# Pacing of the Pool queue's accumulating residual DMAs in phase 2: a small compute instruction with its own semaphore in place of a wait on the preparation semaphore

A Trainium2 kernel in raw Bass, reviewed for correctness before it was run.

## The reference

~~~python
import numpy as np
import jax
import jax.numpy as jnp
def _softmax(x, axis=-1):
    return jax.nn.softmax(x, axis=axis)
def _gelu(x):
    return jax.nn.gelu(x, approximate=True)
def _silu(x):
    return jax.nn.silu(x)
def _sigmoid(x):
    return jax.nn.sigmoid(x)
def _layernorm(x, axis=-1, eps=1e-05):
    m = jnp.mean(x, axis=axis, keepdims=True)
    v = jnp.var(x, axis=axis, keepdims=True)
    return (x - m) / jnp.sqrt(v + eps)
def _scatter_add(tgt, idx, src, axis=0):
    return tgt.at[idx].add(src)
def _segment_sum(src, seg, n):
    return jax.ops.segment_sum(src, seg, n)
kernel_name = 'mk_metaformer_d1_conv_nchw256_r2_1e14a9'
def setup_inputs(seed: int=0):
    np.random.seed(seed)
    _w = jnp.asarray
    def _rec_inputs():
        import jax
        import jax.numpy as jnp
        _gk = jax.random.key(seed)
        x = -0.0002091 + 1 * jax.random.normal(jax.random.fold_in(_gk, 1), (32, 128, 56, 56), jnp.float32)
        return x
    x = _rec_inputs()
    def _L0_conv_setup():
        import jax, jax.numpy as jnp
        import numpy as np
        EPS = 1e-05
        @jax.custom_vjp
        def sign_a(x):
            return jnp.sign(x)
        def _sign_a_fwd(x):
            return (jnp.sign(x), x)
        def _sign_a_bwd(x, g):
            return (g * (jnp.abs(x) <= 1.0).astype(g.dtype),)
        sign_a.defvjp(_sign_a_fwd, _sign_a_bwd)
        @jax.custom_vjp
        def sign_w(x):
            return jnp.sign(x)
        def _sign_w_fwd(x):
            return (jnp.sign(x), None)
        def _sign_w_bwd(_, g):
            return (g,)
        sign_w.defvjp(_sign_w_fwd, _sign_w_bwd)
        def quant_weight_W2(w):
            wc = jnp.clip(w - jnp.mean(w, axis=1, keepdims=True), -1.0, 1.0)
            alpha = jnp.mean(jnp.abs(wc), axis=(1, 2, 3), keepdims=True)
            return sign_w(wc) * alpha
        key = jax.random.key(seed)
        kx, kw, kb, kg, kbt = jax.random.split(key, 5)
        x = jax.random.normal(kx, (32, 128, 56, 56), jnp.float32)
        w = jax.random.normal(kw, (128, 128, 3, 3), jnp.float32) * 0.05
        b = jax.random.normal(kb, (128,), jnp.float32) * 0.01
        gamma = 1.0 + 0.1 * jax.random.normal(kg, (128,), jnp.float32)
        beta = 0.1 * jax.random.normal(kbt, (128,), jnp.float32)
        return {'x': x, 'w': w, 'b': b, 'gamma': gamma, 'beta': beta}
    _L0_conv_all = _L0_conv_setup()
    _L0_conv_in = {k: v for k, v in _L0_conv_all.items() if k in ('w', 'b', 'gamma', 'beta')}
    del _L0_conv_all
    def _L0_ffn_setup():
        import jax, jax.numpy as jnp
        import numpy as np
        B, S, D = (8, 2048, 128)
        H = 4 * D
        CAPACITY = 0.5
        key = jax.random.key(seed)
        ks = jax.random.split(key, 6)
        x = jax.random.normal(ks[0], (B, S, D), dtype=jnp.float32)
        attention_mask = jnp.zeros((B, 1, 1, S), dtype=jnp.float32)
        wr = jax.random.normal(ks[1], (D, 1), dtype=jnp.float32) * 0.02
        br = jnp.zeros((1,), dtype=jnp.float32)
        w1 = jax.random.normal(ks[2], (D, H), dtype=jnp.float32) * 0.02
        b1 = jnp.zeros((H,), dtype=jnp.float32)
        w2 = jax.random.normal(ks[3], (H, D), dtype=jnp.float32) * 0.02
        b2 = jnp.zeros((D,), dtype=jnp.float32)
        return {'x': x, 'attention_mask': attention_mask, 'wr': wr, 'br': br, 'w1': w1, 'b1': b1, 'w2': w2, 'b2': b2}
    _L0_ffn_all = _L0_ffn_setup()
    _L0_ffn_in = {k: v for k, v in _L0_ffn_all.items() if k in ('attention_mask', 'wr', 'br', 'w1', 'b1', 'w2', 'b2')}
    del _L0_ffn_all
    return {'x': x, 'L0_conv_w': _L0_conv_in['w'], 'L0_conv_b': _L0_conv_in['b'], 'L0_conv_gamma': _L0_conv_in['gamma'], 'L0_conv_beta': _L0_conv_in['beta'], 'L0_ffn_attention_mask': _L0_ffn_in['attention_mask'], 'L0_ffn_wr': _L0_ffn_in['wr'], 'L0_ffn_br': _L0_ffn_in['br'], 'L0_ffn_w1': _L0_ffn_in['w1'], 'L0_ffn_b1': _L0_ffn_in['b1'], 'L0_ffn_w2': _L0_ffn_in['w2'], 'L0_ffn_b2': _L0_ffn_in['b2']}
def reference(x, L0_conv_w, L0_conv_b, L0_conv_gamma, L0_conv_beta, L0_ffn_attention_mask, L0_ffn_wr, L0_ffn_br, L0_ffn_w1, L0_ffn_b1, L0_ffn_w2, L0_ffn_b2):
    import jax
    import jax.numpy as jnp
    def _L0_conv_ref(x, w, b, gamma, beta):
        import jax, jax.numpy as jnp
        import numpy as np
        EPS = 1e-05
        @jax.custom_vjp
        def sign_a(x):
            return jnp.sign(x)
        def _sign_a_fwd(x):
            return (jnp.sign(x), x)
        def _sign_a_bwd(x, g):
            return (g * (jnp.abs(x) <= 1.0).astype(g.dtype),)
        sign_a.defvjp(_sign_a_fwd, _sign_a_bwd)
        @jax.custom_vjp
        def sign_w(x):
            return jnp.sign(x)
        def _sign_w_fwd(x):
            return (jnp.sign(x), None)
        def _sign_w_bwd(_, g):
            return (g,)
        sign_w.defvjp(_sign_w_fwd, _sign_w_bwd)
        def quant_weight_W2(w):
            wc = jnp.clip(w - jnp.mean(w, axis=1, keepdims=True), -1.0, 1.0)
            alpha = jnp.mean(jnp.abs(wc), axis=(1, 2, 3), keepdims=True)
            return sign_w(wc) * alpha
        xa = sign_a(x)
        wq = quant_weight_W2(w)
        y = jax.lax.conv_general_dilated(xa, wq, window_strides=(1, 1), padding=[(1, 1), (1, 1)], dimension_numbers=('NCHW', 'OIHW', 'NCHW'))
        y = y + b[None, :, None, None]
        mean = jnp.mean(y, axis=(0, 2, 3), keepdims=True)
        var = jnp.var(y, axis=(0, 2, 3), keepdims=True)
        y = (y - mean) * jax.lax.rsqrt(var + EPS)
        y = y * gamma[None, :, None, None] + beta[None, :, None, None]
        return jax.nn.relu(y)
    def _L0_ffn_ref(x, attention_mask, wr, br, w1, b1, w2, b2):
        import jax, jax.numpy as jnp
        import numpy as np
        B, S, D = (8, 2048, 128)
        H = 4 * D
        CAPACITY = 0.5
        b, s, d = x.shape
        weights = (jnp.einsum('bsd,do->bso', x, wr) + br)[..., 0]
        k = max(1, int(CAPACITY * s))
        kk = k - 1 if k > 1 else 1
        _, idx = jax.lax.top_k(weights, k)
        sel_idx = idx[:, :kk]
        sel = jnp.take_along_axis(x, sel_idx[:, :, None], axis=1)
        h = jax.nn.gelu(jnp.einsum('bkd,dh->bkh', sel, w1) + b1)
        y = jnp.einsum('bkh,hd->bkd', h, w2) + b2
        w_sel = jnp.take_along_axis(weights, sel_idx, axis=1)
        y = y * w_sel[..., None]
        batch_idx = jnp.arange(b)[:, None]
        processed = jnp.zeros_like(x).at[batch_idx, sel_idx].set(y)
        return processed + x
    def _gn(v, G=32, eps=1e-05):
        B_, C_, H_, W_ = v.shape
        g = v.reshape(B_, G, C_ // G, H_, W_)
        m = jnp.mean(g, axis=(2, 3, 4), keepdims=True)
        s = jnp.var(g, axis=(2, 3, 4), keepdims=True)
        return ((g - m) / jnp.sqrt(s + eps)).reshape(v.shape)
    def _ln_c(v, eps=1e-06):
        m = jnp.mean(v, axis=1, keepdims=True)
        s = jnp.var(v, axis=1, keepdims=True)
        return (v - m) / jnp.sqrt(s + eps)
    def _ln_t(v, eps=1e-05):
        m = jnp.mean(v, axis=-1, keepdims=True)
        s = jnp.var(v, axis=-1, keepdims=True)
        return (v - m) / jnp.sqrt(s + eps)
    def _to_tokens(v):
        B_, C_, H_, W_ = v.shape
        return v.reshape(B_, C_, H_ * W_).transpose(0, 2, 1)
    def _from_tokens(t, like):
        B_, C_, H_, W_ = like.shape
        return t.transpose(0, 2, 1).reshape(B_, C_, H_, W_)
    x = x + _L0_conv_ref(_ln_c(x), L0_conv_w, L0_conv_b, L0_conv_gamma, L0_conv_beta)
    t = _to_tokens(x)
    t = t + _L0_ffn_ref(_ln_t(t), L0_ffn_attention_mask, L0_ffn_wr, L0_ffn_br, L0_ffn_w1, L0_ffn_b1, L0_ffn_w2, L0_ffn_b2)
    x = _from_tokens(t, x)
    return x
_drawn_inputs = setup_inputs
def setup_inputs(seed=0):
    import zlib
    import numpy as np
    out = dict(_drawn_inputs(seed))
    spreads = {'L0_ffn_b1': (0.0, 0.8), 'L0_ffn_b2': (0.0, 0.8)}
    factors = {'L0_conv_b': 8.0, 'L0_ffn_wr': 8.0, 'L0_ffn_w1': 8.0, 'L0_ffn_w2': 8.0}
    for name, (base, spread) in spreads.items():
        noise = np.random.default_rng([zlib.crc32(name.encode()), seed]).standard_normal(out[name].shape)
        drawn = base * np.exp(spread * noise) if base else spread * noise
        out[name] = jnp.asarray(drawn.astype(out[name].dtype))
    for name, factor in factors.items():
        out[name] = (out[name] * factor).astype(out[name].dtype)
    return out
~~~

## The kernel before

This version passed the check below.

Parts that the change does not touch are left out, as marked.

~~~python
import numpy as np
import concourse.bass as bass
from concourse import mybir
from contextlib import ExitStack
C = 128
SIDE = 56
TOK = SIDE * SIDE
ROWS = 8
T = ROWS * SIDE
NCH = TOK // T
TAPS = 9
PAD = SIDE + 2
TILE = 112
NT = TOK // TILE
TPG = T // TILE
HID = 512
NB = HID // C
TOP = max(1, int(0.5 * TOK)) - 1
HALF = (NCH + 1) // 2
CAND = 16
SUB = C // CAND
SLEN = TOK // SUB
ROUNDS = 8
MR_ROWS, MR_COLS = 98, 32
EPS = 1e-5
PIECES = 3
T_SCALE = 1024.0
W_TOP = 2.0 ** 14
K_ID, K_CEN, K_STRI, K_TRIU, K_ONES, K_CAND, K_CIDX, K_MHALF, K_END = (
    0, 128, 256, 384, 416, 544, 560, 561, 561 + NT)
def constants():
    t = np.zeros((C, K_END), np.float32)
    p, q = np.arange(C)[:, None], np.arange(C)[None, :]
    t[:, K_ID:K_ID + C] = p == q
    t[:, K_CEN:K_CEN + C] = (p == q) - 1.0 / C
    t[:, K_CAND:K_CAND + CAND - 1] = p % CAND == q[:, 1:CAND]
    t[:, K_STRI:K_STRI + C] = p < q
    t[:, K_TRIU:K_TRIU + MR_COLS] = p <= q[:, :MR_COLS]
    t[:, K_ONES:K_ONES + C] = 1.0
    t[:, K_CIDX] = np.arange(C) % CAND
    t[:, K_MHALF:K_END] = -0.5
    return t
POS = 2 * NB * NCH
RELU_AT = [9, 14, 18, 22, 37, 39, 45]
TRANSPOSE_AT = [1, 3, 4, 5, 9, 10, 11]
VAR_AT = 14
STAT_AT = 23
NORM_AT = [31, 39, 47, 54, 63, 71, 76]
BASE_AT = [34, 42, 52, 58, 65, 73, 79]
ROUTER_AT = [15, 16, 17, 20, 21, 23, 27]
COUNT_AT = [35, 39, 42, 46, 50, 53, 58, 61]
MASK_AT = 66
SCAN_AT = 69
OUT_AT = [19, 24, 29, 33, 38, 45, 52]
def block_kernel(nc, consts, x_in, cw_in, cb_in, gamma_in, beta_in, wr_in, br_in, w1_in, b1_in,
                 w2_in, b2_in, out, n_img):
    f32, f32r = mybir.dt.float32, mybir.dt.float32r
    bf16, f16, i32 = mybir.dt.bfloat16, mybir.dt.float16, mybir.dt.int32
    ALU = mybir.AluOpType
    ACT = mybir.ActivationFunctionType
    AX = mybir.AxisListType
    x_v = x_in.rearrange("b c h w -> (b c) (h w)")
    out_v = out.rearrange("b c h w -> (b c) (h w)")
    y_dram = nc.dram_tensor("y_int", [n_img * C, TOK], f16).ap()
    w_dram = nc.dram_tensor("w_row", [n_img, TOK], f32).ap()
    with ExitStack() as ctx:
        def sb(name, shape, dt):
            return ctx.enter_context(nc.sbuf_tensor(name, shape, dt))
        def sem(name):
            return ctx.enter_context(nc.semaphore(name))
        kt = sb("kt", [C, K_END], f32)
        ident = kt[:, K_ID:K_ID + C]
        centre_r = sb("centre_r", [C, C], f32r)
        ones_b = sb("ones_b", [C, C], bf16)
        cwT = sb("cwT", [C, TAPS, C], bf16)
        w1_h = sb("w1_h", [C, HID], f16)
        w1_l = sb("w1_l", [C, HID], f16)
        w1_s = sb("w1_s", [C, HID], f32)
        w2_c = sb("w2_c", [C, NB, C], f32)
        b1c = sb("b1c", [C, NB], f32)
        cols = sb("cols", [C, 8], f32)
        cb_c, gamma_c, beta_c, b2_c, wr_c, br_c = (cols[:, i:i + 1] for i in range(6))
        wsel_h = sb("wsel_h", [C, 2 * C], f16)
        wsel_l = sb("wsel_l", [C, 2 * C], f16)
        wr_s = sb("wr_s", [C, 1], f32)
        norms = sb("norms", [C, 2], f32)
        roots = sb("roots", [C, 2], f32)
        up = sb("up", [C, 2], f32)
        undo = sb("undo", [C, 2], f32)
        sm = sb("sm", [C, 32], f32)
        (bound, abs_sum, bn_ve, bn_r, mean_y, bias_d) = (sm[:, i:i + 1] for i in range(6))
        half = sm[:, 6:8]
        squares = sm[:, 8:10]
        wmean = sm[:, 16:16 + TAPS]
        bn_mv = sm[:, 26:28]
        ident_b = sb("ident_b", [C, C], bf16)
        steps = sb("steps", [C, ROUNDS], f32)
        candc = sb("candc", [C, ROUNDS], f32)
        neg_b = sb("neg_b", [C, 1], f32)
        cand0 = sb("cand0", [C, 1], f32)
        alpha = sb("alpha", [C, 1], f32)
        bn_s = sb("bn_s", [C, 1], f32)
        bn_t = sb("bn_t", [C, 1], f32)
        xb = [sb(f"xb{b}", [C, TOK], f32) for b in range(2)]
        y16 = [sb(f"y16{b}", [C, TOK], f16) for b in range(2)]
        base = [sb(f"base{b}", [C, TOK], f32) for b in range(2)]
        yo = [sb(f"yo{b}", [C, TOK], f32) for b in range(2)]
        th = sb("th", [C, TOK], f16)
        tl = sb("tl", [C, TOK], f16)
        sg = [yo[b][:, 0:PAD * PAD // 2].bitcast(bf16).rearrange("p (r w) -> p r w", w=PAD) for b in range(2)]
        bnst = base[0][:, 0:n_img * NCH * 6].rearrange("p (g s) -> p g s", s=6)
        xh = [sb(f"xh{b}", [C, T], f32r) for b in range(2)]
        xl = [sb(f"xl{b}", [C, T], f32r) for b in range(2)]
        zr = [sb(f"zr{b}", [C, T], f32) for b in range(2)]
        ur = [sb(f"ur{b}", [C, T], f32) for b in range(2)]
        tr = [sb(f"tr{b}", [C, T], f32) for b in range(2)]
        hs = [sb(f"hs{b}", [C, NB, T], f32) for b in range(2)]
        cw, cwc = (o[:, TOK - C * TAPS:TOK] for o in yo)
        cwa = base[1][:, 0:C * TAPS]
        cws = base[1][:, C * TAPS:C * TAPS * 3 // 2].bitcast(bf16).rearrange("o (t i) -> o t i", i=C)
        w1_f = base[1][:, 2 * C * TAPS:2 * C * TAPS + HID]
        rows = sb("rows", [C, TOK], bf16)
        st = sb("st", [TILE, NT, 6], f32)
        stw = sb("stw", [TILE, 6, NT], f32)
        rm = sb("rm", [TILE, 2, NT], f32)
        rms = sb("rms", [NT, PIECES, 2, TILE], bf16)
        rrest = sb("rrest", [NT, 2, TILE], f32)
        wrow = sb("wrow", [NCH, T], f32)
        wse = sb("wse", [C, SLEN], f32)
        junk = sb("junk", [C, SLEN], bf16)
        wk = sb("wk", [MR_ROWS, MR_COLS], f32)
        mk = sb("mk", [MR_ROWS, 8, MR_COLS], f32)
        mks = sb("mks", [MR_ROWS, PIECES, MR_COLS], bf16)
        grest = sb("grest", [MR_ROWS, MR_COLS], f32)
        et = sb("et", [MR_COLS, MR_ROWS], f32)
        srch = sb("srch", [C, 8], f32)
        lo_c, cand_c, rowg_c, rowe_c, off_c, idx_c = (srch[:, i:i + 1] for i in range(6))
        cnt_c = sb("cnt_c", [C, 1], f16)
        cand_sel = sb("cand_sel", [C, CAND - 1], f16)
        reached = sb("reached", [C, CAND - 1], f32)
        ps = ctx.enter_context(nc.psum_tensor("ps", [C, 8, 512], f32))
        H_BANK, Y_BANK, T_BANK, BC0, BC1 = 0, 4, 5, 6, 7
        CEN_BANK, CONV_BANK = 0, 2
        ties_sb = mk[:, 2, :]
        cnt_ps = ps[:, T_BANK, 0:CAND - 1]
        off_ps = ps[0:MR_ROWS, T_BANK, T:T + 1]
        cw_loaded = sem("cw_loaded")
        kt_loaded = sem("kt_loaded")
        x0_begun = sem("x0_begun")
        params_in = sem("params_in")
        prep = sem("prep")
        prep_pool = sem("prep_pool")
        squares_ready = sem("squares_ready")
        squares_summed = sem("squares_summed")
        bound_ready = sem("bound_ready")
        bound_rooted = sem("bound_rooted")
        cw_centred = sem("cw_centred")
        abs_summed = sem("abs_summed")
        cw_signed = sem("cw_signed")
        cw_transposed = sem("cw_transposed")
        tables_ready = sem("tables_ready")
        var_bn_ready = sem("var_bn_ready")
        bn_rooted = sem("bn_rooted")
        cw_ready = sem("cw_ready")
        border_clear = sem("border_clear")
        x_in_s = [sem(f"x_in{b}") for b in range(2)]
        xh_ready = sem("xh_ready")
        split_ready = sem("split_ready")
        centred = sem("centred")
        signed = sem("signed")
        conv_done = sem("conv_done")
        y_copied = sem("y_copied")
        bn_taken = sem("bn_taken")
        y_saved = [sem(f"y_saved{b}") for b in range(2)]
        coef_ready = sem("coef_ready")
        xy_in = [[sem(f"xy_in{b}_{part}") for part in range(2)] for b in range(2)]
        relu_ready = sem("relu_ready")
        x1_ready = [sem(f"x1_ready{i}") for i in range(2)]
        transposed = sem("transposed")
        stats_taken = sem("stats_taken")
        stat_step = sem("stat_step")
        var_ready = sem("var_ready")
        rstd_ready = sem("rstd_ready")
        mr_ready = sem("mr_ready")
        stat_rows = sem("stat_rows")
        rms_h = sem("rms_h")
        rms_ready = sem("rms_ready")
        norm_rows_in = sem("norm_rows_in")
        bc_stats = sem("bc_stats")
        u_ready = sem("u_ready")
        t_ready = sem("t_ready")
        base_ready = sem("base_ready")
        th_ready = sem("th_ready")
        tl_ready = sem("tl_ready")
        w_done = sem("w_done")
        w_taken = sem("w_taken")
        w_saved = sem("w_saved")
        w_search_in = sem("w_search_in")
        w_mask_in = sem("w_mask_in")
        part_counts = sem("part_counts")
        counts_summed = sem("counts_summed")
        search_step = sem("search_step")
        mask_step = sem("mask_step")
        ties_ready = sem("ties_ready")
        ties_t = sem("ties_t")
        ties_copied = sem("ties_copied")
        ties_scanned = sem("ties_scanned")
        gate_ready = sem("gate_ready")
        gate_rows_in = sem("gate_rows_in")
        bc_gate = sem("bc_gate")
        h_done = sem("h_done")
        h_ready = sem("h_ready")
        y_done = sem("y_done")
        y_taken = sem("y_taken")
        gated = sem("gated")
        out_ready = sem("out_ready")
        out_saved = [sem(f"out_saved{b}") for b in range(2)]
        def wait_count(eng, semaphore, value):
            if not (isinstance(value, int) and value <= 0):
                eng.wait_ge(semaphore, value)
        def await_x1(eng, n, b, c):
            wait_count(eng, x1_ready[(b + c) % 2], ((n - b) * NCH // 2 + (b * NCH + c) // 2 + 1) * 16
                       if is_int(n) else (n - b) * NCH * 8 + ((b * NCH + c) // 2 + 1) * 16)
        def pairs(eng, body, first, last, lo, hi):
            for n in range(lo, first):
                body(n, n % 2)
            turns = (last - first) // 2
            with eng.Fori(0, turns) as k:
                body(k * 2 + first, first % 2)
                body(k * 2 + (first + 1), (first + 1) % 2)
            for n in range(first + 2 * turns, hi):
                body(n, n % 2)
        def is_int(n):
            return isinstance(n, int)
        def has(n, low=0, high=n_img):
            return not is_int(n) or low <= n < high
        def cut(t, c, size=T):
            return t[:, c * size:(c + 1) * size]
        LOW_PART_AT = [p + 1 for p in NORM_AT]
        def due(table, shift, n, b, pos):
            steps = [table] if is_int(table) else table
            found = []
            for at, m, mb in ((pos, n + shift, (b + shift) % 2), (pos + POS, n + shift - 1, (b + shift + 1) % 2)):
                if at in steps and has(m):
                    found.append((m, mb, steps.index(at)))
            return found
        def done(table, shift, n, pos):
            steps = [table] if is_int(table) else table
            if is_int(n):
                return sum((m - shift) * POS + p < n * POS + pos for m in range(n_img) for p in steps)
            return (n + shift) * len(steps) + (sum(p < pos for p in steps) - sum(p - POS >= pos for p in steps))
        MASK_STEPS = 9
        PART = (slice(0, HALF * T), slice(HALF * T, TOK))
        P1 = (1, n_img - 1)
        P2 = (3, n_img - 3)
        block = ctx.enter_context(nc.Block())
        @block.sync
        def _(sp):
            sp.dma_start(cw, cw_in.rearrange("o i h w -> o (i h w)")).then_inc(cw_loaded, 16)
            sp.dma_start(xb[0][:, 0:HALF * T], x_v[0:C, 0:HALF * T]).then_inc(x0_begun, 16)
            sp.dma_start(xb[0][:, HALF * T:TOK], x_v[0:C, HALF * T:TOK]).then_inc(x_in_s[0], 16)
            sp.dma_start(xb[1][:, :], x_v[C:2 * C, :]).then_inc(x_in_s[1], 16)
            sp.dma_start(w1_f, w1_in).then_inc(params_in, 16)
            sp.dma_start(w2_c[:, :, :], w2_in.rearrange("(n p) d -> p n d", p=C)).then_inc(params_in, 16)
            for i, p in enumerate((cb_in, gamma_in, beta_in, b2_in)):
                sp.dma_start(cols[:, i:i + 1], p.rearrange("(c a) -> c a", a=1)).then_inc(params_in, 16)
            sp.dma_start(wr_c, wr_in).then_inc(params_in, 16)
            sp.dma_start(br_c, br_in.rearrange("(a n) -> a n", a=1).to_broadcast([C, 1])).then_inc(params_in, 16)
            for j in range(NB):
                sp.dma_start(b1c[:, j:j + 1], b1_in[j * C:(j + 1) * C].rearrange("(c a) -> c a", a=1)
                             ).then_inc(params_in, 16)
            def load_x(n, b, part):
                sp.dma_start(xb[b][:, PART[part]], x_v[bass.ds(n * C, C), PART[part]]).then_inc(xy_in[b][part], 16)
            def load_y(n, b, part):
                sp.dma_start(y16[b][:, PART[part]], y_dram[bass.ds(n * C, C), PART[part]]
                             ).then_inc(xy_in[b][part], 16)
            def phase1(n, b):
                sp.wait_ge(split_ready, (n + 1) * NCH)
                if has(n + 2):
                    sp.dma_start(xb[b][:, :], x_v[bass.ds((n + 2) * C, C), :]).then_inc(x_in_s[b], 16)
                else:
                    for part in range(2):
                        load_x(n + 2 - n_img, b, part)
                sp.wait_ge(y_copied, (n + 1) * NCH)
                sp.dma_start(y_dram[bass.ds(n * C, C), :], y16[b][:, :]).then_inc(y_saved[b], 16)
            pairs(sp, phase1, 1, n_img - 2, 0, n_img)
            for b in range(2):
                sp.wait_ge(y_saved[b], 16 * (n_img // 2))
                sp.wait_ge(bn_taken, (n_img - 1 + b) * NCH)
                for part in range(2):
                    load_y(b, b, part)
            def store(n, b, part):
                sp.wait_ge(out_ready, n * NCH + (HALF, NCH)[part])
                sp.dma_start(out_v[bass.ds(n * C, C), PART[part]], yo[b][:, PART[part]]).then_inc(out_saved[b], 16)
            def phase2(n, b):
                if has(n + 2, 2):
                    sp.wait_ge(base_ready, n * NCH + HALF)
                    load_x(n + 2, b, 0)
                    load_y(n + 2, b, 0)
                if has(n - 1):
                    sp.wait_ge(gate_ready, n)
                    for s in range(PIECES):
                        sp.dma_start(rows[64 + s:65 + s, :].rearrange("a (r t) -> a r t", t=MR_COLS),
                                     mks[:, s, :]).then_inc(gate_rows_in, 16)
                if has(n + 1):
                    sp.wait_ge(rms_ready, n + 2)
                    for q in range(2):
                        for s in range(PIECES):
                            sp.dma_start(rows[32 * q + s:32 * q + s + 1, :].rearrange("a (j p) -> a j p", p=TILE),
                                         rms[:, s, q, :]).then_inc(norm_rows_in, 16)
                if has(n):
                    sp.wait_ge(w_taken, n + 1)
                    sp.dma_start(w_dram[bass.ds(n, 1), :].rearrange("a (c t) -> (a c) t", t=T),
                                 wrow[:, :]).then_inc(w_saved, 16)
                    sp.wait_ge(w_saved, (n + 1) * 16)
                    w_n = w_dram[bass.ds(n, 1), :]
                    sp.dma_start(wse[:, :], w_n.rearrange("a (s t) -> s a t", s=SUB).to_broadcast([SUB, CAND, SLEN])
                                 ).then_inc(w_search_in, 16)
                    sp.dma_start(wk[:, :], w_n.rearrange("a (r t) -> (a r) t", t=MR_COLS)).then_inc(w_mask_in, 16)
                if has(n + 2, 2):
                    sp.wait_ge(base_ready, (n + 1) * NCH)
                    load_x(n + 2, b, 1)
                    load_y(n + 2, b, 1)
                if has(n - 1):
                    store(n - 1, 1 - b, 0)
                    store(n - 1, 1 - b, 1)
            pairs(sp, phase2, *P2, -2, n_img + 1)
            for b in range(2):
                sp.wait_ge(out_saved[b], 32 * (n_img // 2))
        @block.gpsimd
        def _(pool):
            for b in range(2):
                nc.gpsimd.memset(sg[b], 0.0).then_inc(border_clear, 1)
            nc.gpsimd.memset(wsel_h[:, :], 0.0).then_inc(prep_pool, 1)
            nc.gpsimd.memset(wsel_l[:, :], 0.0).then_inc(prep_pool, 1)
            pool.wait_ge(bound_ready, 1)
            nc.gpsimd.tensor_tensor(roots[:, :], norms[:, :], half, ALU.pow).then_inc(bound_rooted, 1)
            pool.wait_ge(var_bn_ready, 1)
            nc.gpsimd.tensor_tensor(bn_r, bn_ve, kt[:, K_MHALF:K_MHALF + 1], ALU.pow).then_inc(bn_rooted, 1)
            def residual(n, b, c):
                pool.wait_ge(prep_pool, 2)
                pool.wait_ge(relu_ready, n * NCH + c + 1)
                nc.gpsimd.dma_start(cut(xb[b], c), zr[(b + c) % 2][:, :],
                                    accum_op=ALU.add).then_inc(x1_ready[(b + c) % 2], 16)
            def low_part(n, b, c):
                pool.wait_ge(th_ready, n * NCH + c + 1)
                nc.gpsimd.tensor_tensor(cut(tl, c), tr[(b + c) % 2][:, :], cut(th, c),
                                        ALU.subtract).then_inc(tl_ready, 1)
            def add_base(m, b, c):
                g = m * NCH + c
                pool.wait_ge(gated, g + 1)
                pool.wait_ge(base_ready, g + 1)
                nc.gpsimd.tensor_tensor(cut(yo[b], c), cut(yo[b], c), cut(base[b], c),
                                        ALU.add).then_inc(out_ready, 1)
            def phase2(n, b):
                for pos in range(POS):
                    for m, mb, _ in due(VAR_AT + 1, 1, n, b, pos):
                        pool.wait_ge(var_ready, m + 1)
                        nc.gpsimd.tensor_tensor(rm[:, 0, :], stw[:, 5, :], kt[0:TILE, K_MHALF:K_END],
                                                ALU.pow).then_inc(rstd_ready, 1)
                    for m, mb, c in due(RELU_AT, 2, n, b, pos):
                        residual(m, mb, c)
                    for m, mb, c in due(LOW_PART_AT, 1, n, b, pos):
                        if has(m - 1):
                            pool.wait_ge(h_done, ((m - 1) * NCH + c + 1) * NB)
                            pool.wait_ge(w_done, m)
                        low_part(m, mb, c)
                    for m, mb, c in due([p + 1 for p in OUT_AT], -1, n, b, pos):
                        add_base(m, mb, c)
            pairs(pool, phase2, *P2, -2, n_img + 1)
        @block.scalar
        def _(act):
            act.dma_start(kt[:, :], consts).then_inc(kt_loaded, 16)
            act.wait_ge(cw_centred, 1)
            nc.scalar.activation(cwa, cwc, ACT.Abs, accum_out=abs_sum).then_inc(abs_summed, 1)
            nc.scalar.activation(cws, cwc.rearrange("o (i t) -> o t i", t=TAPS),
                                 ACT.Sign).then_inc(cw_signed, 1)
            for t in range(TAPS):
                act.wait_ge(cw_transposed, t + 1)
                nc.scalar.activation(cwT[:, t, :], ps[:, t % 2, 0:C // 2].bitcast(bf16),
                                     ACT.Copy).then_inc(cw_ready, 1)
            def sign(n, b, c):
                g = n * NCH + c
                act.wait_ge(centred, g + 1)
                if c == 0:
                    if has(n - 2):
                        act.wait_ge(conv_done, (n - 1) * NCH)
                    if is_int(n) and n < 2:
                        act.wait_ge(border_clear, n + 1)
                bank = CEN_BANK + (b + c) % 2
                nc.scalar.activation(sg[b][:, 1 + c * ROWS:1 + (c + 1) * ROWS, 1:1 + SIDE],
                                     ps[:, bank, 0:T].rearrange("p (r w) -> p r w", w=SIDE),
                                     ACT.Sign).then_inc(signed, 1)
            for c in range(NCH):
                sign(0, 0, c)
            def phase1(n, b):
                for c in range(NCH):
                    act.wait_ge(conv_done, n * NCH + c + 1)
                    if c == 0 and has(n - 2):
                        act.wait_ge(y_saved[b], (n - b) * 8)
                        act.wait_ge(bn_taken, (n - 1) * NCH)
                    nc.scalar.activation(cut(y16[b], c), ps[:, CONV_BANK + (b + c) % 2, 0:T],
                                         ACT.Copy).then_inc(y_copied, 1)
                    if has(n + 1):
                        sign(n + 1, 1 - b, c)
            pairs(act, phase1, 3, n_img - 1, 0, n_img)
            act.wait_ge(coef_ready, 2)
            def phase2(n, b):
                for pos in range(POS):
                    slot, j = divmod(pos, 2 * NB)
                    if j < NB and has(n):
                        g = n * NCH + slot
                        act.wait_ge(h_done, g * NB + j + 1)
                        if j == 0:
                            wait_count(act, y_done, g - 1)
                        nc.scalar.activation(hs[(b + slot) % 2][:, j, :], ps[:, H_BANK + j, 0:T],
                                             ACT.Gelu_apprx_tanh, bias=b1c[:, j:j + 1],
                                             scale=undo[:, 1:2]).then_inc(h_ready, 1)
                    if j == 2 * NB - 1 and (has(n) and slot > 0 or slot == 0 and has(n - 1)):
                        c = (slot - 1) % NCH
                        m, mb = (n, b) if slot > 0 else (n - 1, 1 - b)
                        act.wait_ge(y_done, m * NCH + c + 1)
                        if c == 0 and has(m - 2):
                            act.wait_ge(out_saved[mb], (m - mb) * 16)
                        nc.scalar.activation(cut(yo[mb], c), ps[:, Y_BANK, 0:T], ACT.Identity,
                                             bias=b2_c).then_inc(y_taken, 1)
                    for m, mb, c in due(RELU_AT, 2, n, b, pos):
                        if c in (0, HALF):
                            act.wait_ge(xy_in[mb][c // HALF], (m - mb) * 16 + 32)
                        await_x1(act, m, mb, c - 2)
                        nc.scalar.activation(zr[(mb + c) % 2][:, :], cut(y16[mb], c), ACT.Relu,
                                             bias=bn_t[:, :], scale=bn_s[:, :]).then_inc(relu_ready, 1)
                    for m, mb, c in due(LOW_PART_AT, 1, n, b, pos):
                        if has(m - 1):
                            act.wait_ge(h_done, ((m - 1) * NCH + c + 1) * NB)
                            act.wait_ge(w_done, m)
                        act.wait_ge(t_ready, m * NCH + c + 1)
                        nc.scalar.activation(cut(th, c), tr[(mb + c) % 2][:, :], ACT.Copy).then_inc(th_ready, 1)
            pairs(act, phase2, *P2, -2, n_img + 1)
        @block.vector
        def _(dve):
# ... lines 442 to 446 left out
            V = nc.vector
            dve.wait_ge(kt_loaded, 16)
            V.tensor_copy(ident_b[:, :], ident).then_inc(tables_ready, 1)
            V.tensor_copy(centre_r[:, :], kt[:, K_CEN:K_CEN + C]).then_inc(tables_ready, 1)
            def split(n, b, c):
                g = n * NCH + c
# ... lines 453 to 463 left out
            dve.wait_ge(cw_loaded, 16)
            link(V.tensor_reduce(wmean, cw.rearrange("o (i t) -> o t i", t=TAPS), AX.X, ALU.add))
            link(V.tensor_scalar(wmean, wmean, 1.0 / C, None, ALU.mult))
            cw3 = cw.rearrange("o (i t) -> o i t", t=TAPS)
# ... lines 468 to 489 left out
            dve.wait_ge(params_in, 16 * N_PARAMS)
            V.tensor_copy(cand_sel[:, :], kt[:, K_CAND:K_CAND + CAND - 1])
            V.tensor_copy(ones_b[:, :], kt[:, K_ONES:K_ONES + C])
            V.memset(half, 0.5)
            V.tensor_tensor(squares[:, 0:1], wr_c, wr_c, ALU.mult)
            link(V.tensor_tensor(w1_s[:, :], w1_f, w1_f, ALU.mult))
            V.tensor_reduce(squares[:, 1:2], w1_s[:, :], AX.X, ALU.add).then_inc(squares_ready, 1)
            phase1(1, 1)
            dve.wait_ge(squares_summed, 1)
            link(V.tensor_scalar(norms[:, :], ps[:, BC0, 0:2], float(C), 1e-30, ALU.mult, ALU.add))
            V.tensor_scalar(norms[:, 1:2], norms[:, 1:2], 1.0 / C, None, ALU.mult).then_inc(bound_ready, 1)
            phase1(2, 0)
# ... lines 502 to 508 left out
            link(V.tensor_scalar(wr_s[:, :], wr_c, up[:, 0:1], None, ALU.mult))
            dve.wait_ge(prep_pool, 2)
            V.tensor_copy(w1_h[:, :], w1_s[:, :])
            link(V.tensor_copy(wsel_h[:, C:C + 1], wr_s[:, :]))
            V.tensor_tensor(w1_l[:, :], w1_s[:, :], w1_h[:, :], ALU.subtract)
            link(V.tensor_tensor(wsel_l[:, C:C + 1], wr_s[:, :], wsel_h[:, C:C + 1], ALU.subtract))
            link(V.scalar_tensor_tensor(lo_c, br_c, -1.0, br_c, ALU.mult, ALU.max))
            link(V.tensor_tensor(bound, roots[:, 0:1], lo_c, ALU.add))
            link(V.tensor_scalar(bound.bitcast(i32), bound.bitcast(i32), 0x7F800000, None, ALU.bitwise_and))
            link(V.tensor_scalar(neg_b[:, :], bound, -2.0, None, ALU.mult))
            for r in range(ROUNDS):
                last = V.tensor_scalar(steps[:, r:r + 1], neg_b[:, :], -2.0 / CAND ** (r + 1), None, ALU.mult)
            link(last)
            link(V.tensor_scalar(candc[:, :], steps[:, :], kt[:, K_CIDX:K_CIDX + 1], None, ALU.mult))
            link(V.tensor_tensor(cand0[:, :], neg_b[:, :], candc[:, 0:1], ALU.add))
            pairs(dve, phase1, 3, n_img - 1, 3, n_img)
            batch_stats(n_img - 1, (n_img - 1) % 2, NCH - 1)
# ... lines 526 to 528 left out
            link(V.tensor_scalar(alpha[:, :], abs_sum, 1.0 / (C * TAPS), None, ALU.mult))
            link(V.scalar_tensor_tensor(mean_y, bn_mv[:, 0:1], alpha[:, :], cb_c, ALU.mult, ALU.add))
            link(V.tensor_scalar(bn_ve, bn_mv[:, 1:2], alpha[:, :], alpha[:, :], ALU.mult, ALU.mult))
            V.tensor_scalar(bn_ve, bn_ve, EPS, None, ALU.add).then_inc(var_bn_ready, 1)
            link(V.tensor_tensor(bias_d, cb_c, mean_y, ALU.subtract))
            dve.wait_ge(bn_rooted, 1)
            link(V.tensor_tensor(bn_r, bn_r, gamma_c, ALU.mult))
            V.tensor_tensor(bn_s[:, :], bn_r, alpha[:, :], ALU.mult).then_inc(coef_ready, 1)
            V.scalar_tensor_tensor(bn_t[:, :], bias_d, bn_r, beta_c, ALU.mult, ALU.add).then_inc(coef_ready, 1)
            def tile_stats(m, c):
                dve.wait_ge(transposed, m * NCH + c + 1)
# ... lines 540 to 542 left out
            STAT_STEPS = 6
# ... lines 544 to 547 left out
            def token_variance(m):
                dve.wait_ge(stats_taken, (m + 1) * NCH)
                V.tensor_tensor(mean2, st[:, :, 1], st[:, :, 4], ALU.add)
                link_stat(V.tensor_tensor(dif, st[:, :, 1], st[:, :, 4], ALU.subtract), m, 1)
                V.tensor_tensor(m2sum, st[:, :, 2], st[:, :, 5], ALU.add)
                link_stat(V.tensor_tensor(sq, dif, dif, ALU.mult), m, 2)
                link_stat(V.scalar_tensor_tensor(var_c, sq, C / 4.0, m2sum, ALU.mult, ALU.add), m, 3)
                V.tensor_scalar(ve_c, var_c, 1.0 / C / T_SCALE ** 2, EPS / T_SCALE ** 2, ALU.mult,
                                ALU.add).then_inc(var_ready, 1)
            def mean_over_std(m):
                dve.wait_ge(rstd_ready, m + 1)
# ... lines 559 to 579 left out
            def token_base(m, b, c):
# ... lines 581 to 585 left out
                V.scalar_tensor_tensor(cut(base[b], c), tr[ring][:, :], 1.0 / T_SCALE, cut(xb[b], c), ALU.mult,
                                       ALU.add).then_inc(base_ready, 1)
            def take_router(n):
                dve.wait_ge(w_done, n + 1)
                if has(n - 1):
                    dve.wait_ge(w_saved, n * 16)
                V.tensor_scalar(wrow[:, :], ps[0:NCH, T_BANK, 0:T], undo[0:NCH, 0:1], br_c[0:NCH, :],
                                ALU.mult, ALU.add).then_inc(w_taken, 1)
            SEARCH_STEPS = 3 * ROUNDS - 1
            def count_above(n, r):
# ... lines 596 to 599 left out
                with nc.allow_low_precision(reason="integers up to SLEN"):
                    V.tensor_scalar(junk[:, :], wse[:, :], cand0[:, :] if r == 0 else cand_c, None, ALU.is_ge,
                                    ALU.add, accum_out=cnt_c[:, :]).then_inc(part_counts, 1)
            def choose(n, r):
                dve.wait_ge(counts_summed, n * ROUNDS + r + 1)
                V.tensor_scalar(reached[:, :], cnt_ps, float(TOP), None, ALU.is_ge, ALU.add,
                                accum_out=idx_c).then_inc(search_step, 1)
            def raise_end(n, r):
                dve.wait_ge(search_step, n * SEARCH_STEPS + 3 * r + 1)
                V.tensor_scalar(lo_c, idx_c, steps[:, r:r + 1], neg_b[:, :] if r == 0 else lo_c,
                                ALU.mult, ALU.add).then_inc(search_step, 1)
            def next_candidate(n, r):
                dve.wait_ge(search_step, n * SEARCH_STEPS + 3 * r + 2)
                if r + 1 < ROUNDS:
                    V.tensor_scalar(cand_c, lo_c, candc[:, r + 1:r + 2], None, ALU.add).then_inc(search_step, 1)
            above, at_least, ties, keep, chosen, gate = (mk[:, i, :] for i in range(6))
            R = slice(0, MR_ROWS)
# ... lines 617 to 619 left out
            def find_ties(n):
# ... lines 621 to 624 left out
                link_mask(V.tensor_tensor(ties, at_least, above, ALU.subtract), n, 2)
                V.tensor_reduce(rowg_c[R, :], above, AX.X, ALU.add)
                V.tensor_reduce(rowe_c[R, :], ties, AX.X, ALU.add).then_inc(ties_ready, 1)
            def copy_ties(n):
                dve.wait_ge(ties_t, n + 1)
                V.tensor_copy(et[:, :], ps[0:MR_COLS, T_BANK, 0:MR_ROWS])
                V.tensor_copy(off_c[R, :], off_ps).then_inc(ties_copied, 1)
            def gates(n):
                dve.wait_ge(ties_scanned, n + 1)
                dve.wait_ge(ties_copied, n + 1)
                link_mask(V.tensor_scalar(keep, ps[R, T_BANK, C:C + MR_COLS], off_c[R, :], float(TOP),
                                          ALU.add, ALU.is_le), n, 3)
                link_mask(V.tensor_tensor(keep, keep, ties, ALU.mult), n, 4)
                link_mask(V.tensor_tensor(chosen, above, keep, ALU.add), n, 5)
                link_mask(V.tensor_tensor(gate, chosen, wk[:, :], ALU.mult), n, 6)
                link_mask(V.tensor_copy(mks[:, 0, :], gate), n, 7)
# ... lines 641 to 689 left out
        def _(pe):
            M = nc.tensor.matmul
# ... lines 692 to 723 left out
            pe.wait_ge(squares_ready, 1)
            M(ps[:, BC0, 0:2], kt[:, K_ONES:K_ONES + C], squares, start=True, stop=True).then_inc(squares_summed, 1)
            pairs(pe, phase1, *P1, 1, n_img)
            pe.wait_ge(y_copied, n_img * NCH)
# ... lines 728 to 801 left out
            def transpose_ties(n):
                pe.wait_ge(ties_ready, n + 1)
                R = slice(0, MR_ROWS)
                nc.tensor.transpose(ps[0:MR_COLS, T_BANK, 0:MR_ROWS], ties_sb, ident[R, R])
                M(off_ps, kt[R, K_ONES:K_ONES + MR_ROWS], rowg_c[R, :], start=True, stop=False)
                M(off_ps, kt[R, K_STRI:K_STRI + MR_ROWS], rowe_c[R, :], start=False, stop=True).then_inc(ties_t, 1)
            def scan_ties(n):
                pe.wait_ge(ties_copied, n + 1)
                M(ps[0:MR_ROWS, T_BANK, C:C + MR_COLS], et[:, :], kt[0:MR_COLS, K_TRIU:K_TRIU + MR_COLS],
                  start=True, stop=True).then_inc(ties_scanned, 1)
            def phase2(n, b):
# ... lines 813 to 838 left out
N_PARAMS = 12
_INS = ["x", "L0_conv_w", "L0_conv_b", "L0_conv_gamma", "L0_conv_beta", "L0_ffn_wr", "L0_ffn_br",
        "L0_ffn_w1", "L0_ffn_b1", "L0_ffn_w2", "L0_ffn_b2"]
def kernel(**inputs):
# ... lines 843 to 848 left out
    args = [nc.dram_tensor(name, a.shape, mybir.dt.from_np(a.dtype), kind="ExternalInput").ap()
            for name, a in arrays.items()]
    shape = arrays["x"].shape
    args.append(nc.dram_tensor("result", shape, mybir.dt.float32, kind="ExternalOutput").ap())
# ... lines 853 to 856 left out
~~~

## The change

Each residual step adds the ReLU output in `zr` onto the image in `xb` with an accumulating DMA issued from the Pool queue. The change drops the wait on `prep_pool`, a condition met long before phase 2. In its place a one-element add on Pool goes between the `relu_ready` wait and the DMA, so that a real engine instruction stands in front of every residual DMA. The add writes a private cell `gap` and counts on `gap_passed`, and each add waits for the one before it.

~~~diff
--- before.py
+++ after.py
@@ -97,8 +97,9 @@
         steps = sb("steps", [C, ROUNDS], f32)
         candc = sb("candc", [C, ROUNDS], f32)
         neg_b = sb("neg_b", [C, 1], f32)
         cand0 = sb("cand0", [C, 1], f32)
+        gap = sb("gap", [1, 1], f32)
         alpha = sb("alpha", [C, 1], f32)
         bn_s = sb("bn_s", [C, 1], f32)
         bn_t = sb("bn_t", [C, 1], f32)
         xb = [sb(f"xb{b}", [C, TOK], f32) for b in range(2)]
@@ -175,8 +176,9 @@
         coef_ready = sem("coef_ready")
         xy_in = [[sem(f"xy_in{b}_{part}") for part in range(2)] for b in range(2)]
         relu_ready = sem("relu_ready")
         x1_ready = [sem(f"x1_ready{i}") for i in range(2)]
+        gap_passed = sem("gap_passed")
         transposed = sem("transposed")
         stats_taken = sem("stats_taken")
         stat_step = sem("stat_step")
         var_ready = sem("var_ready")
@@ -337,10 +339,11 @@
             nc.gpsimd.tensor_tensor(roots[:, :], norms[:, :], half, ALU.pow).then_inc(bound_rooted, 1)
             pool.wait_ge(var_bn_ready, 1)
             nc.gpsimd.tensor_tensor(bn_r, bn_ve, kt[:, K_MHALF:K_MHALF + 1], ALU.pow).then_inc(bn_rooted, 1)
             def residual(n, b, c):
-                pool.wait_ge(prep_pool, 2)
                 pool.wait_ge(relu_ready, n * NCH + c + 1)
+                wait_count(pool, gap_passed, n * NCH + c)
+                nc.gpsimd.tensor_tensor(gap[:, :], kt[0:1, 0:1], kt[0:1, 0:1], ALU.add).then_inc(gap_passed, 1)
                 nc.gpsimd.dma_start(cut(xb[b], c), zr[(b + c) % 2][:, :],
                                     accum_op=ALU.add).then_inc(x1_ready[(b + c) % 2], 16)
             def low_part(n, b, c):
                 pool.wait_ge(th_ready, n * NCH + c + 1)
~~~

## The check

The check is the build for the chip, then a run in the instruction-level simulator with its race detector on. The run must end, and the outputs must be finite and agree with the reference within bounds. The ways it can end:

A. it passes
B. a data race: two accesses to the same memory (SBUF, PSUM or DRAM) that nothing orders, a PSUM bank conflict among them
C. a semaphore race: a wait that different increments can meet, or an increment or clear that is not ordered with a wait and can change what the wait sees
D. deadlock or hang: instructions wait on each other for ever, whether the build finds the cycle, the simulator stops, or the run times out
E. NaN or inf turns up in an output or on the way
F. wrong values: finite, but they differ from the reference by more than the check allows
G. a read of memory that was never written or still holds another tile's data, or an access out of bounds
H. the build refuses the kernel: no space, an operand or instruction that the hardware rules do not allow, or a check of the builder such as low-precision accumulation
I. the chip stops the program with an error

## The review, before the run

**Ordering of the DMA (least trusted).** The DMA reads `zr[(b + c) % 2]` and reads and writes `cut(xb[b], c)`. Before, `pool.wait_ge(relu_ready, n * NCH + c + 1)` stood directly in front of it. Now a wait on `gap_passed` and a `tensor_tensor` stand between.
- Pool still passes the `relu_ready` wait earlier in its own in-order stream, so the DMA is issued only after ACT's ReLU has completed.
- Even if the wait were attached to the add, a Pool DMA's descriptors come from the Q7 cores, which take Pool's instructions in order.
- The loads of `xb` and `y16` reach Pool through ACT, which waits `xy_in[mb][c // HALF]` before the ReLU.
- The DMA does not wait for its own add. It does not touch `gap`, so it need not.

**Reuse of `zr` and of `x1_ready`.** These are unchanged. ACT calls `await_x1(act, m, mb, c - 2)` before it rewrites a ring slot. At most one DMA per `x1_ready` semaphore is therefore in flight, and partial increments of two transfers cannot mix.

**`gap`, write after write.** Only Pool writes it and nobody reads it. Consecutive Pool instructions alone would not prove the order of the writes, but `wait_count(pool, gap_passed, n * NCH + c)` does.
- Call g waits for g increments, which is every earlier add.
- For g = 0 the value is the integer 0, and `wait_count` skips it.

**Counts over all trips.** All of `RELU_AT` lies below `POS` = 56, so `due` never takes the entry from the previous image. Within a pass c runs 0 to 6 in order.
- With 32 images the shift of 2 gives m = 0 to 4 before the loop.
- `Fori` makes 13 turns with n = 3 to 28, so m = 5 to 30.
- n = 29 after the loop gives m = 31.
- That is 224 calls with g = 0 to 223 in order and no gaps. A turn's first symbolic wait, m * 7, equals the increments already issued.
- The only increments come from the add itself, so no other event can meet the wait. A wait on the previous Pool add cannot form a cycle.

**The read of `kt[0:1, 0:1]`.** ACT's DMA writes `kt` and DVE waits `kt_loaded`. Pool later waits `var_bn_ready`, which DVE increments, before any residual. Pool already reads `kt` for the `bn_r` power at that point. The element is the identity's 1.0, so the sum is 2.0 and finite.

**The removed `prep_pool` wait.** It covered Pool's own memsets of `wsel_h` and `wsel_l`, which the residual does not touch. DVE still has `dve.wait_ge(prep_pool, 2)` before it fills them. That precedes `var_bn_ready`, so Pool also learns of the memsets through that wait. The `sg` memsets, which alias `yo`, go by `border_clear` through ACT's `sign` and reach Pool the same way. No order is lost.

**Build.**
- The new tensor takes 4 bytes per partition. The large buffers total roughly 160 KB, below the limit of about 208 KB.
- The shift keeps the element alignment of the later fp32, bf16 and f16 tensors.
- The kernel declares about 79 semaphores, against the 256 on the core, of which some are reserved.
- The add is fp32 on one SBUF partition with no PSUM operand, which GpSimd may run.
- The wait value has the same form as the existing `relu_ready` one.
- A pass that removed the add because its result is unread would hang the next wait. The add carries a semaphore increment, so this is unlikely.

**End of run.** The 224th increment of `gap_passed` is never waited for. Pool still runs the later `add_base` steps, and SP waits for those through `out_ready`.

**Numerics.** No value that reaches the output changes.

Chances: A 93%, B 2%, C 1%, D 1.5%, E 0.2%, F 0.5%, G 0.3%, H 1.2%, I 0.3%.

Forecast: A

## The result

The version passed the check. It also gave the right result on a Trainium2 chip.

## An earlier try

An earlier version of this change failed with a data race:

~~~text
RaceCondition: Single-core race (core 0)
READ(gap) without proper synchronization with prior op WRITE(gap) which is Pool instruction #13, but this READ is only synchronized with Pool instructions through #12.
Prior Instruction I-454 :  PL TensorTensor wait:S[relu_ready]>=1 out=[dt.float32@gap_set:[[1, 1], [1, 1]]] in=[dt.float32@gap_set:[[1, 1], [1, 1]], dt.float32@gap_set:[[1, 1], [1, 1]]] op=AluOpType.add 
Current Instruction I-457 :  PL TensorTensor wait:S[relu_ready]>=2 out=[dt.float32@gap_set:[[1, 1], [1, 1]]] in=[dt.float32@gap_set:[[1, 1], [1, 1]], dt.float32@gap_set:[[1, 1], [1, 1]]] op=AluOpType.add 
~~~

From that version to this one:

~~~diff
--- before.py
+++ after.py
@@ -171,18 +171,19 @@
         signed = sem("signed")
         conv_done = sem("conv_done")
         y_copied = sem("y_copied")
         bn_taken = sem("bn_taken")
         y_saved = [sem(f"y_saved{b}") for b in range(2)]
         coef_ready = sem("coef_ready")
         xy_in = [[sem(f"xy_in{b}_{part}") for part in range(2)] for b in range(2)]
         relu_ready = sem("relu_ready")
         x1_ready = [sem(f"x1_ready{i}") for i in range(2)]
+        gap_passed = sem("gap_passed")
         transposed = sem("transposed")
         stats_taken = sem("stats_taken")
         stat_step = sem("stat_step")
         var_ready = sem("var_ready")
         rstd_ready = sem("rstd_ready")
         mr_ready = sem("mr_ready")
         stat_rows = sem("stat_rows")
         rms_h = sem("rms_h")
         rms_ready = sem("rms_ready")
@@ -326,28 +327,28 @@
                     store(n - 1, 1 - b, 0)
                     store(n - 1, 1 - b, 1)
             pairs(sp, phase2, *P2, -2, n_img + 1)
             for b in range(2):
                 sp.wait_ge(out_saved[b], 32 * (n_img // 2))
         @block.gpsimd
         def _(pool):
             for b in range(2):
                 nc.gpsimd.memset(sg[b], 0.0).then_inc(border_clear, 1)
-            nc.gpsimd.memset(gap[:, :], 0.0)
             nc.gpsimd.memset(wsel_h[:, :], 0.0).then_inc(prep_pool, 1)
             nc.gpsimd.memset(wsel_l[:, :], 0.0).then_inc(prep_pool, 1)
             pool.wait_ge(bound_ready, 1)
             nc.gpsimd.tensor_tensor(roots[:, :], norms[:, :], half, ALU.pow).then_inc(bound_rooted, 1)
             pool.wait_ge(var_bn_ready, 1)
             nc.gpsimd.tensor_tensor(bn_r, bn_ve, kt[:, K_MHALF:K_MHALF + 1], ALU.pow).then_inc(bn_rooted, 1)
             def residual(n, b, c):
                 pool.wait_ge(relu_ready, n * NCH + c + 1)
-                nc.gpsimd.tensor_tensor(gap[:, :], gap[:, :], gap[:, :], ALU.add)
+                wait_count(pool, gap_passed, n * NCH + c)
+                nc.gpsimd.tensor_tensor(gap[:, :], kt[0:1, 0:1], kt[0:1, 0:1], ALU.add).then_inc(gap_passed, 1)
                 nc.gpsimd.dma_start(cut(xb[b], c), zr[(b + c) % 2][:, :],
                                     accum_op=ALU.add).then_inc(x1_ready[(b + c) % 2], 16)
             def low_part(n, b, c):
                 pool.wait_ge(th_ready, n * NCH + c + 1)
                 nc.gpsimd.tensor_tensor(cut(tl, c), tr[(b + c) % 2][:, :], cut(th, c),
                                         ALU.subtract).then_inc(tl_ready, 1)
             def add_base(m, b, c):
                 g = m * NCH + c
                 pool.wait_ge(gated, g + 1)
~~~

## Which parts matter

Each of these was run through the same check:

- the change without its part at lines 341 to 343 (from `pool.wait_ge(prep_pool, 2)`) of the kernel before: passed the check

## Why

**The `gap` cell.** Every residual step writes the same four bytes from the same engine. The earlier try had `nc.gpsimd.tensor_tensor(gap[:, :], gap[:, :], gap[:, :], ALU.add)` with no increment and no wait on the previous add.

The detector refused it. The read of `gap` in the add with `wait:S[relu_ready]>=2` was not ordered after the write in the add with `wait:S[relu_ready]>=1`. Those values are `n * NCH + c + 1` for image 0, chunks 0 and 1, so the fault stood between the first two calls. Program order on Pool did not count. The Trainium skill's page on the GPSIMD engine says that consecutive Pool instructions are no barrier between the Q7 cores; the stale read it reports is of partitions that a different core wrote, while `gap` lies on one partition, so the page does not show that the earlier try would go wrong on silicon.

This version differs in two ways. The sources are now `kt[0:1, 0:1]`, so `gap` is never read. The add carries `.then_inc(gap_passed, 1)`, and `wait_count(pool, gap_passed, n * NCH + c)` precedes it, which orders write after write. Both came together, so no run shows whether either alone would have passed. New sources without the wait would leave an unordered write after write; not run.

**The count.** Call g waits for g increments, all from earlier adds.
- Unrolled passes n = -2 to 2 give images 0 to 4, which is 35 adds.
- The loop's first call is image 5, chunk 0, and waits for 5 * 7 = 35.
- Thirteen turns cover images 5 to 30, and pass n = 29 covers image 31, for 224 adds in all.

A wait for `n * NCH + c + 1` would have asked for the add's own increment and stopped Pool at the first call; not run. Without the increment, the second call's wait for 1 could never be met; not run.

**The source read.** ACT's DMA fills `kt`. DVE passes `dve.wait_ge(kt_loaded, 16)` and later increments `var_bn_ready`. Pool waits for that before `bn_r` and before any residual. The earlier try needed a memset of `gap`; this one needs none.

**The DMA behind the add.** The accumulate reads `zr` and updates `xb`. The tool message shows that in the earlier try the `relu_ready` wait sat on the add; the DMA is not printed there. With the wait on the add, the DMA relies on standing after that add in Pool's stream. The pass shows that this arrangement raised no race in this version, though the place of the waits here is not printed. The DMA needs nothing from `gap`. Ring reuse is unchanged: ACT calls `await_x1(act, m, mb, c - 2)` before it rewrites a `zr` slot.

**The removed wait.** `pool.wait_ge(prep_pool, 2)` covered Pool's memsets of `wsel_h` and `wsel_l`, which the residual does not touch. DVE still passes `dve.wait_ge(prep_pool, 2)` before it fills them and before it increments `var_bn_ready`. The check raised no race and no wrong value from its removal.

**What stays open.** The run without the edit at lines 341 to 343 also passed. That run keeps the old `prep_pool` wait and has no add. It shows that the two declarations are harmless and that, with the old wait in place, the add is not needed for the check. No run shows whether the add spaces the DMAs as meant, or what it costs.

## On a chip

The version also gave the right result on a Trainium2 chip, so the correctness of that run is not open; how often it was run is not shown. Neither result shows whether the one-element add delays the residual DMA on silicon. The Trainium skill's DMA page says that an accumulating DMA leaves its bytes unguarded between its read and its write, so on the chip the order of accesses to `xb` rests on the semaphores in the code and on the DMA standing behind the add in Pool's stream.

## The review in hindsight

The forecast was right. The step that bears most on the earlier failure is the one on `gap`: "Consecutive Pool instructions alone would not prove the order of the writes", followed by the `wait_count` line that does. The earlier try failed for want of an order between consecutive adds, there reported as a read of `gap` after a write.

The count of 224 calls, with the loop's first wait met by the 35 increments already issued, ruled out the hang that a self-wait could bring. The review also allowed for the `relu_ready` wait being attached to the add, which is where the tool message places it in the earlier try.

It gave least trust to the order of the DMA, while the earlier try broke at the `gap` cell itself. That is a matter of ranking and not a flaw in the argument, since the review argued both places.

## What to carry to other kernels

When a scratch cell is written on every trip by one engine, check its order as for any shared buffer: the detector refused successive Pool adds that read and wrote one cell, although a single queue issued them. A semaphore that the instruction raises, and that its next trip waits for, is one way to order those trips; any other reader or writer of the cell needs its own check. Take sources that are already loaded and ordered, so that the scratch is never read. Then count the self-wait over the unrolled trips and the first loop trip: call g must wait for g increments and not g + 1.
